# A change to a kernel

A Trainium2 kernel in raw Bass. Each change is traced through the code before it is run; then its result is given, and at the end why.

## The inputs

From the reference program:

~~~python
kernel_name = 'mk_conv_seq_d1_conv_nchw128_3d322e'
~~~

The reference program's inputs, by name, type and shape:

~~~text
x: float32 [32, 128, 56, 56]
L0_conv_w1: float32 [128, 128, 3, 3]
L0_conv_alpha1: float32 [1]
L0_conv_gamma1: float32 [128]
L0_conv_beta1: float32 [128]
L0_conv_w2: float32 [128, 128, 3, 3]
L0_conv_alpha2: float32 [1]
L0_conv_gamma2: float32 [128]
L0_conv_beta2: float32 [128]
~~~

## The kernel

This version passes the check below. Parts that the changes do not touch are left out, as marked.

~~~python
from contextlib import ExitStack
import concourse.bass as bass
import numpy as np
from concourse import mybir
F32 = mybir.dt.float32
F32R = mybir.dt.float32r
BF16 = mybir.dt.bfloat16
ALU = mybir.AluOpType
ACT = mybir.ActivationFunctionType
BN_EPS = 1e-5
Q_MIN, Q_MAX = -4.0, 3.0
ROUND = 12582912.0
SCALE = 24.0
SLOTS = 10
XBUFS = 7
ARENA_XBUFS = 6
KEPT = 4
HALVED = 2
def residual_block(nc, x, w1, alpha1, gamma1, beta1, w2, alpha2, gamma2, beta2, out):
# ... lines 20 to 51 stand in the diff
    oi = out.rearrange("b c h w -> b c (h w)")
    y1_dram = nc.dram_tensor("conv1_spill", (SPILL, C, PIX), F32, kind="Internal").ap()
    y2_dram = nc.dram_tensor("conv2_spill", (SPILL, C, PIX), F32, kind="Internal").ap()
    with ExitStack() as ctx:
        def sb(name, shape, dt):
            return ctx.enter_context(nc.sbuf_tensor(name, shape, dt))
# ... lines 58 to 84 stand in the diff
        alpha = sb("alpha_s", [C, 2], F32)
        alpha_squared = sb("alpha_squared", [C, 2], F32)
# ... lines 87 to 93 stand in the diff
        psum = ctx.enter_context(nc.psum_tensor("conv_psum", [C, 8, 512], F32))
        w_raw = [slots[:, SLOTS - 1, W + k * C * TAPS:W + (k + 1) * C * TAPS] for k in range(2)]
        w_int = [slots[:, SLOTS - 2, W:W + C * SUMS // 2].bitcast(BF16),
                 nc.alloc_sbuf_tensor_at("w2_int", [C, SUMS * C], BF16,
                                         offset=w2_base + PIX * 4 - SUMS * C * 2)[:, :]]
# ... lines 99 to 110 left out
        w_int_ready = [sem("w1_int_ready"), sem("w2_int_ready")]
        transposed = sem("transposed")
        wT_ready = sem("wT_ready")
        x_landed = [sem(f"x_landed{b}") for b in range(2)]
        y1_landed = [sem(f"y1_landed{b}") for b in range(2)]
        y1_stored = [sem(f"y1_stored{b}") for b in range(2)]
# ... lines 117 to 127 stand in the diff
        chunk_done = sem("chunk_done")
        evac_done = sem("evac_done")
        squared = sem("squared")
        totalled = sem("totalled")
        shift_ready = sem("shift_ready")
# ... lines 133 to 135 left out
        res_landed = [sem(f"res_landed{b}") for b in range(XBUFS)]
        y2_landed = [sem(f"y2_landed{b}") for b in range(XBUFS)]
# ... lines 138 to 155 stand in the diff
        def two_of_four(p, r0, first):
            rows = slot(p, r0, r0 + WINO).rearrange("c (r n) -> c r n", n=4 * W)
# ... lines 158 to 162 left out
        def rows_of(ap):
            return ap.rearrange("c (r w) -> c r w", w=W)
        def window(plane, r0, r1):
            at = LEAD + r0 * PITCH
            return plane[:, at:at + (r1 - r0) * PITCH].rearrange("c (r w) -> c r w", w=PITCH)[:, :, 0:W]
        def run_length(rows):
            return (rows * PITCH - 1 + 1) // 2 * 2
        def run(plane, r0, r1, shift):
            at = LEAD + r0 * PITCH + shift
            return plane[:, at:at + run_length(r1 - r0)]
        def bank_run(bank, rows):
            return psum[:, bank, 0:run_length(rows)]
        def bank_rows(bank, rows):
            at = bank * 512 - min(bank, 1)
# ... lines 177 to 188 stand in the diff
            return psum[:, W_BANK[k][h], :].bitcast(BF16)
        def clip_taps(k):
# ... lines 191 to 212 left out
            return out_stored[j % XBUFS], 16 * sum(len(parts_of(i)) for i in range(j % XBUFS, j + 1, XBUFS))
        block = ctx.enter_context(nc.Block())
# ... lines 215 to 221 stand in the diff
            sp.dma_start(w_raw[0], w1.rearrange("o c a b -> o (c a b)")).then_inc(w_landed[0], 16)
            top = (WINO - 1) * W
            sp.dma_start(slot(0, WINO - 1, H), xi[0, :, top:PIX]).then_inc(x0_rest_landed, 16)
            sp.dma_start(slot(0, 0, WINO - 1), xi[0, :, 0:top]).then_inc(x0_top_landed, 16)
            sp.dma_start(slot(1), xi[1]).then_inc(x_landed[1], 16)
# ... lines 227 to 233 stand in the diff
                    sp.wait_ge(w_int_ready[1], 1)
                if old is not None:
                    squared_through(old)
                    sp.wait_ge(y1_stored[b], lot * 16 + 16)
                sp.dma_start(slot(m), dram_image(xi, m)).then_inc(x_landed[b], 16)
            def phase1_store(k, b, lot):
                squared_through(k)
                if not (isinstance(lot, int) and lot == 0):
                    sp.wait_ge(y1_stored[b], lot * 16)
                sp.dma_start(dram_image(y1_dram, k), slot(k)).then_inc(y1_stored[b], 16)
# ... lines 244 to 277 left out
            def load_residual(j):
                sp.dma_start(xbuf[j % XBUFS], xi[FINAL[j][1]]).then_inc(res_landed[j % XBUFS], 16)
# ... lines 280 to 300 stand in the diff
                    sp.wait_ge(added, PARTS_BEFORE[j + 1])
                    load_residual(j + XBUFS)
                if j + TURN < IMAGES and FINAL[j + TURN][2] is not None:
                    load_y2(j + TURN)
            for j in range(IMAGES - XBUFS, IMAGES):
                sp.wait_ge(*stored(j))
        @block.gpsimd
        def _(pool):
            nc.gpsimd.memset(minus_half[:, :], -0.5).then_inc(half_ready, 1)
            nc.gpsimd.memset(ident[:, :], 0.0).then_inc(ident_zeroed, 1)
# ... lines 311 to 332 stand in the diff
        def _(act):
            for k, v in enumerate((gamma1, beta1, gamma2, beta2)):
                act.dma_start(gb[:, k:k + 1], v.rearrange("(c n) -> c n", n=1)).then_inc(small_landed, 16)
            def take(k, h, first, end, plane, scale):
                n = end - first
                nc.scalar.activation(wT[k][:, first:end, :],
                                     w_bank(k, h)[:, plane * C:(plane + n) * C].rearrange("c (t o) -> c t o", o=C),
                                     ACT.Copy, scale=scale).then_inc(wT_ready, 1)
# ... lines 341 to 351 left out
            def take_w2(h):
# ... lines 353 to 356 left out
                if h == 1:
                    take(1, 1, 8, 9, 0, SCALE)
                    take(1, 1, 12, 18, 1, -SCALE / 6)
# ... lines 360 to 400 stand in the diff
                nc.scalar.activation(into, y, ACT.Square,
                                     bias=minus_shift[:, phase:phase + 1],
                                     accum_out=sums[b][:, col:col + 1]).then_inc(squared, 1)
            def relu(m, part):
# ... lines 405 to 488 stand in the diff
                    count = PARTS_BEFORE[j] + n + 1
# ... lines 490 to 495 left out
                    act.dma_start(oi[image][:, r0 * W:r1 * W], z).then_inc(out_stored[j % XBUFS], 16)
        @block.vector
        def _(dve):
            steps = [0]
            def link(ins):
                steps[0] += 1
                ins.then_inc(dve_step, 1)
                dve.wait_ge(dve_step, steps[0])
# ... lines 504 to 509 left out
            nc.vector.reciprocal(tiny[:, 2:4], alpha[:, :]).then_inc(alpha_ready, 1)
# ... lines 511 to 513 left out
            def stt(out, in0, scalar, in1):
                return nc.vector.scalar_tensor_tensor(out=out, in0=in0, scalar=scalar, in1=in1,
                                                      op0=ALU.mult, op1=ALU.add)
            def at_least(semaphore, count):
                if not (isinstance(count, int) and count == 0):
                    dve.wait_ge(semaphore, count)
            def q_of(j, n=1):
# ... lines 521 to 611 stand in the diff
                al = alpha[:, phase:phase + 1]
                gm, be = (gb[:, 2 * phase + k:2 * phase + k + 1] for k in range(2))
# ... lines 614 to 622 left out
                nc.vector.tensor_scalar(v, t, BN_EPS, None, ALU.add).then_inc(var_ready, 1)
# ... lines 624 to 626 left out
                dve.wait_ge(var_ready, phase + 1)
                dve.wait_ge(powed, phase + 1)
# ... lines 629 to 631 left out
                nc.vector.tensor_scalar(affine[:, phase, 1:2], minus_mean, affine[:, phase, 0:1], be,
# ... lines 633 to 643 stand in the diff
            integer_taps(0).then_inc(w_int_ready[0], 1)
            lo_direct(0, 0)
            dve.wait_ge(w_int_ready[0], 1)
            for n in range(SUM_OPS - 1):
                link(sum_taps(0, n))
# ... lines 649 to 691 stand in the diff
            for j, (p, _, spilled) in enumerate(FINAL):
# ... lines 693 to 697 left out
                for r0, r1 in parts_of(j):
                    z = slot(p, r0, r1)
                    nc.vector.scalar_tensor_tensor(out=z, in0=z, scalar=affine[:, 1, 0:1],
                                                   in1=xbuf[b][:, r0 * W:r1 * W],
                                                   op0=ALU.mult, op1=ALU.add).then_inc(added, 1)
        @block.tensor
        def _(pe):
            def transpose_lot(k, h):
                first, end = W_LOTS[k][h]
                for t in range(first, end):
# ... lines 708 to 744 stand in the diff
                    for half in range(2):
                        last = nc.tensor.matmul(bank_run(CHUNK_BANK[j], r1 - r0),
                                                w[:, kh * 3 + kw, :],
# ... lines 748 to 790 stand in the diff
    import concourse.bacc as bacc
# ... lines 792 to 794 left out
    for name in _INS:
        a = np.ascontiguousarray(inputs[name])
        arrays[f"in_{name}"] = a
        args.append(nc.dram_tensor(f"in_{name}", a.shape, mybir.dt.from_np(a.dtype), kind="ExternalInput").ap())
# ... lines 799 to 802 left out
~~~

## The check

Each version is built for the chip and then run in the instruction-level simulator with its race detector on. The run must end, and the outputs must be finite and agree with the reference within bounds. A version can fail by a data race, a semaphore race, a deadlock, NaN or inf, wrong values, a read of memory that it has not written, or a refusal by the build. The simulator fills memory that was never written with NaN and refuses most reads of bytes that still belong to an earlier tile.

## Change 1, to the kernel above

~~~diff
--- before.py
+++ after.py
@@ -20,32 +20,38 @@
     IMAGES, C, H, W = x.shape
     TAPS = w1.shape[2] * w1.shape[3]
     PIX = H * W
-    TILES = 9
+    GROUPS = 2
+    G_TILES = 5
+    TILES = GROUPS * G_TILES
     WINO = 4 * TILES
     N = TILES * W
-    CHUNKS = [(36, 43), (43, 50), (50, 56)]
+    CHUNKS = [(40, 48), (48, 56)]
     NC = len(CHUNKS)
     PITCH = W + 1
+    N_RUN = TILES * PITCH
+    N_SIZE = (N_RUN + 7) // 8 * 8
     LEAD = 1
     M = 6
     PAIRS = M // 2
-    M_BANK = range(M)
-    CHUNK_BANK = [6, 7, 6]
+    QUAD = 4
+    M_BANK = [2, 4, 6, 0, 4, 6]
+    CHUNK_BANK = [2, 3]
     D_ROWS = H - WINO + 1
     D_PLANE = LEAD + D_ROWS * PITCH + 1
-    V_PLANE = LEAD + M * TILES * PITCH
+    P_PLANE = (LEAD + 2 * TILES * PITCH + 7) // 8 * 8
+    D_SIZE = (D_PLANE + 7) // 8 * 8
     RELU_PARTS = [(WINO - 1, H), (0, WINO - 1)]
     NR = len(RELU_PARTS)
     SUMS = TAPS + 12
     WEIGHTS = TAPS + 15
     M_WEIGHT = [12, 15, 18, 21, 9, 6]
     NSQ = 3
-    SUM_COLS = 4 + NC
+    SUM_COLS = 4 + NC + 4
     COLS = SUM_COLS + NSQ
     SPILL = IMAGES - SLOTS
     STEPS = 2 * IMAGES
     AHEAD = 3
-    PADS = 2 * 4 + 2
+    PADS = 2 * (2 * PAIRS + 2) + 2
     LSQ_G = float(np.float32(1.0) / np.sqrt(np.float32(float(C * C * TAPS) * Q_MAX)))
     assert C == 128 and CHUNKS[0][0] == WINO and CHUNKS[-1][1] == H and SLOTS % 2 == 0 and SPILL % 2 == 0
     xi = x.rearrange("b c h w -> b c (h w)")
@@ -58,27 +64,33 @@
         def sem(name):
             return ctx.enter_context(nc.semaphore(name))
         slots = sb("slots", [C, SLOTS, W + PIX], F32)
-        AT = [0, PIX, 2 * PIX, 3 * PIX, 4 * PIX, 5 * PIX]
-        TEMPS = 5 * PIX + 2 * ((D_PLANE + 7) // 8 * 8)
-        size = TEMPS + 4 * N
-        assert WEIGHTS * C <= PIX and 6 * TILES * W <= PIX and V_PLANE <= PIX and size >= ARENA_XBUFS * PIX
+        AT_W, AT_D = 0, PIX
+        AT_QP = AT_D + 2 * D_SIZE + 2 * N_SIZE
+        AT_V = AT_QP + 6 * N
+        AT_P = AT_V + M * N
+        TEMPS = AT_P + 2 * PAIRS * P_PLANE
+        XBUF_AT = [AT_W, AT_QP + 6 * N - PIX, AT_V, AT_D, AT_P, TEMPS - PIX]
+        size = TEMPS + 2 * N_SIZE
+        assert WEIGHTS * C <= PIX and AT_D + PIX <= XBUF_AT[1] and 6 * N >= PIX
+        assert AT_P + PIX <= AT_P + 3 * P_PLANE <= TEMPS - PIX
         base = (nc.sbuf_base + 31) // 32 * 32
         sb("plane_arena", [C, size], F32)
         def placed(name, n, dt, start):
             return nc.alloc_sbuf_tensor_at(name, [C, n], dt, offset=base + start * 4)
-        w1T = nc.alloc_sbuf_tensor_at("w1T", [C, WEIGHTS, C], F32R, offset=base + AT[0] * 4)
+        w1T = nc.alloc_sbuf_tensor_at("w1T", [C, WEIGHTS, C], F32R, offset=base + AT_W * 4)
         w2_base = (nc.sbuf_base + 31) // 32 * 32
         sb("w2_arena", [C, PIX], F32)
         wT = [w1T, nc.alloc_sbuf_tensor_at("w2T", [C, WEIGHTS, C], F32R, offset=w2_base)]
-        q_rows = placed("q_rows", 4 * N, F32, AT[1])
-        p_rows = placed("p_rows", 2 * N, F32, AT[1] + 4 * N)
-        v_rows = placed("v_rows", M * N, F32, AT[2])
-        v_plane = [placed(f"v_{part}", V_PLANE, F32R, AT[3 + k]) for k, part in enumerate(("hi", "lo"))]
-        d_plane = [placed(f"d_{part}", D_PLANE, F32R, AT[5] + k * ((D_PLANE + 7) // 8 * 8))
-                   for k, part in enumerate(("hi", "lo"))]
-        m1, m3, d1, s1 = (placed(name, N, F32, TEMPS + k * N) for k, name in enumerate(("m1", "m3", "d1", "s1")))
-        xbuf = [placed(f"xbuf{b}", PIX, F32, b * PIX)[:, :] for b in range(ARENA_XBUFS)]
-        xbuf.insert(5, nc.alloc_sbuf_tensor_at("xbuf_w2", [C, PIX], F32, offset=w2_base)[:, :])
+        q_rows = placed("q_rows", 4 * N, F32, AT_QP)
+        p_rows = placed("p_rows", 2 * N, F32, AT_QP + 4 * N)
+        v_rows = placed("v_rows", M * N, F32, AT_V)
+        v_plane = [[placed(f"v{k}_{part}", P_PLANE, F32R, AT_P + (2 * k + h) * P_PLANE) for k in range(PAIRS)]
+                   for h, part in enumerate(("hi", "lo"))]
+        d_plane = [placed(f"d_{part}", D_PLANE, F32R, AT_D + h * D_SIZE) for h, part in enumerate(("hi", "lo"))]
+        m1, m3 = (placed(name, N_RUN, F32, AT_D + 2 * D_SIZE + k * N_SIZE) for k, name in enumerate(("m1", "m3")))
+        d1, s1 = (placed(name, N_RUN, F32, TEMPS + k * N_SIZE) for k, name in enumerate(("d1", "s1")))
+        xbuf = [placed(f"xbuf{b}", PIX, F32, XBUF_AT[b])[:, :] for b in range(ARENA_XBUFS)]
+        xbuf.append(nc.alloc_sbuf_tensor_at("xbuf_w2", [C, PIX], F32, offset=w2_base)[:, :])
         ident = sb("ident", [C, C], BF16)
         alpha_in = sb("alpha_in", [C, 2], F32)
         gb = sb("gamma_beta", [C, 4], F32)
@@ -87,7 +99,7 @@
         tiny = sb("tiny", [C, 16], F32)
         minus_half = sb("minus_half", [C, 1], F32)
         affine = sb("affine", [C, 2, 2], F32)
-        squares = sb("squares", [C, (H - WINO) * W], BF16)
+        squares = sb("squares", [C, 2 * N], BF16)
         sums = [sb(f"sums{b}", [C, COLS], F32) for b in range(2)]
         totals = sb("totals", [C, 2, COLS], F32)
         minus_shift = sb("minus_shift", [C, 2], F32)
@@ -117,11 +129,14 @@
         y2_stored = [sem(f"y2_stored{b}") for b in range(2)]
         qp_ready = sem("qp_ready")
         v_ready = sem("v_ready")
-        hi_ready = sem("hi_ready")
-        lo_ready = sem("lo_ready")
-        pool_lo_ready = sem("pool_lo_ready")
+        hi_ready = [sem(f"hi{k}_ready") for k in range(PAIRS)]
+        lo_ready = [sem(f"lo{k}_ready") for k in range(PAIRS)]
+        direct_hi_ready = sem("direct_hi_ready")
+        direct_lo_ready = sem("direct_lo_ready")
         relu_ready = sem("relu_ready")
         m_done = sem("m_done")
+        outer_done = sem("outer_done")
+        outer_rows_ready = sem("outer_rows_ready")
         m_copied = sem("m_copied")
         sums_ready = sem("sums_ready")
         rows_ready = sem("rows_ready")
@@ -138,18 +153,17 @@
         added = sem("added")
         final_ready = sem("final_ready")
         out_stored = [sem(f"out_stored{b}") for b in range(XBUFS)]
-        HI = PAIRS + 1
-        LO = 1
-        PLO = 3
         SR = 6
         RR = 4
+        OR = 4
+        OD = 2
         def slot(p, r0=0, r1=H):
             a, b = (r0 + 1) * W, (r1 + 1) * W
             if isinstance(p, int):
                 return slots[:, p % SLOTS, a:b]
             return slots[:, bass.ds(p % SLOTS, 1), a:b].rearrange("c s n -> c (s n)")
         def every_fourth(p, r0):
-            return slot(p, 0, WINO).rearrange("c (r four w) -> c r four w", four=4, w=W)[:, :, r0, :]
+            return slot(p, 0, WINO).rearrange("c (g r four w) -> c g r four w", g=GROUPS, four=4, w=W)[:, :, :, r0, :]
         def outer_two(p):
             rows = slot(p, 0, WINO).rearrange("c (r four w) -> c r four w", four=4, w=W)
             return rows[:, :, 0:4:3, :]
@@ -177,12 +191,22 @@
             flat = psum.rearrange("c b n -> c (b n)")[:, at:at + rows * PITCH]
             col = min(bank, 1)
             return flat.rearrange("c (r w) -> c r w", w=PITCH)[:, :, col:col + W]
+        def group_rows(bank):
+            return psum[:, bank:bank + GROUPS, 0:G_TILES * PITCH].rearrange("c g (r w) -> c g r w", w=PITCH)[:, :, :, 0:W]
+        G_RUN = run_length(G_TILES)
+        def group_runs(bank):
+            return psum[:, bank:bank + GROUPS, 0:G_RUN]
+        def grouped(ap):
+            return ap.rearrange("c (g n) -> c g n", g=GROUPS)[:, :, 0:G_RUN]
+        def rows_in_group(ap, grp):
+            return ap[:, grp * G_TILES * PITCH:(grp + 1) * G_TILES * PITCH].rearrange(
+                "c (r w) -> c r w", w=PITCH)[:, :, 0:W]
         def pair_window(half, k):
-            return window(v_plane[half], 2 * k * TILES, 2 * (k + 1) * TILES)
+            return window(v_plane[half][k], 0, 2 * TILES)
         def pair_rows(k):
             return rows_of(v_rows[:, 2 * k * N:2 * (k + 1) * N])
         W_LOTS = [[(0, 8), (8, 9), (9, 17), (17, SUMS)], [(0, 8), (8, 16), (16, SUMS)]]
-        W_BANK = [[0, 1, 2, 3], [6, 7, 0]]
+        W_BANK = [[0, 1, 4, 5], [2, 3, 0]]
         EXPLICIT = 10
         TAKES = 6
         def w_bank(k, h):
@@ -215,7 +239,7 @@
         @block.sync
         def _(sp):
             def squared_through(g):
-                sp.wait_ge(squared, g * NSQ + NSQ)
+                sp.wait_ge(squared, g * NSQ + (NSQ + 1))
             for k, a in enumerate((alpha1, alpha2)):
                 sp.dma_start(alpha_in[:, k:k + 1], a.rearrange("(a n) -> a n", a=1).to_broadcast([C, 1])
                              ).then_inc(alpha_landed, 16)
@@ -227,7 +251,7 @@
             sp.dma_start(w_raw[1], w2.rearrange("o c a b -> o (c a b)")).then_inc(w_landed[1], 16)
             sp.dma_start(slot(2), xi[2]).then_inc(x_landed[0], 16)
             def phase1_load(m, b, old=None, lot=None):
-                sp.wait_ge(v_ready, (m - 2) * PAIRS + PAIRS)
+                sp.wait_ge(qp_ready, (m - 2) * 2 + 2)
                 if isinstance(m, int) and m == SLOTS - 2:
                     sp.wait_ge(wT_ready, TAKES)
                 if isinstance(m, int) and m == SLOTS - 1:
@@ -280,21 +304,22 @@
             def load_y2(j):
                 sp.wait_ge(*stored(j - TURN))
                 sp.dma_start(slot(FINAL[j][0]), y2_dram[FINAL[j][2]]).then_inc(y2_landed[j % XBUFS], 16)
-            sp.wait_ge(m_done, IMAGES * M + 1)
+            sp.wait_ge(m_done, IMAGES * QUAD + 1)
             load_residual(0)
             sp.wait_ge(v_ready, STEPS * PAIRS)
             load_residual(1)
-            sp.wait_ge(lo_ready, STEPS * LO)
-            sp.wait_ge(pool_lo_ready, STEPS * PLO)
+            for k in range(PAIRS):
+                sp.wait_ge(lo_ready[k], STEPS)
             load_residual(2)
+            sp.wait_ge(chunk_done, STEPS * NC)
+            sp.wait_ge(sums_ready, STEPS * SR - 2)
+            load_residual(3)
+            sp.wait_ge(m_done, STEPS * QUAD)
+            load_residual(4)
             for b in range(2):
                 sp.wait_ge(y2_stored[b], 16 * (SPILL // 2))
-            sp.wait_ge(chunk_done, STEPS * NC)
-            sp.wait_ge(m_done, STEPS * M)
-            load_residual(3)
-            load_residual(4)
+            sp.wait_ge(outer_done, STEPS * OD)
             load_residual(5)
-            sp.wait_ge(sums_ready, STEPS * SR)
             load_residual(6)
             for j in range(IMAGES):
                 if j + XBUFS < IMAGES:
@@ -311,22 +336,26 @@
             pool.wait_ge(ident_zeroed, 1)
             nc.gpsimd.affine_select(out=ident[:, :], in_=ident[:, :], compare_op=ALU.not_equal, fill=1.0, base=0,
                                     pattern=[[-1, C]], channel_multiplier=1).then_inc(ident_ready, 1)
-            for plane in (*v_plane, *d_plane):
+            for plane in (*v_plane[0], *v_plane[1], *d_plane):
                 nc.gpsimd.memset(plane[:, 0:LEAD].bitcast(F32), 0.0).then_inc(pads_ready, 1)
                 rows = (plane.shape[1] - LEAD) // PITCH
                 nc.gpsimd.memset(plane[:, LEAD:LEAD + rows * PITCH].rearrange("c (r w) -> c r w", w=PITCH)
                                  [:, :, W:PITCH].bitcast(F32), 0.0).then_inc(pads_ready, 1)
             for plane in d_plane:
                 nc.gpsimd.memset(plane[:, D_PLANE - 1:D_PLANE].bitcast(F32), 0.0).then_inc(pads_ready, 1)
-            def lo_of_pairs(g):
-                for k in range(PAIRS):
-                    pool.wait_ge(hi_ready, g * HI + (k + 2))
-                    nc.gpsimd.tensor_tensor(pair_window(1, k), pair_rows(k), pair_window(0, k).bitcast(F32),
-                                            ALU.subtract).then_inc(pool_lo_ready, 1)
+            def lo_of_pair(g, k):
+                pool.wait_ge(hi_ready[k], g + 1)
+                nc.gpsimd.tensor_tensor(pair_window(1, k), pair_rows(k), pair_window(0, k).bitcast(F32),
+                                        ALU.subtract).then_inc(lo_ready[k], 1)
             pool.wait_ge(half_ready, 1)
             for k in range(2):
-                with pool.Fori(k * IMAGES, (k + 1) * IMAGES) as g:
-                    lo_of_pairs(g)
+                lo_of_pair(k * IMAGES, 0)
+                lo_of_pair(k * IMAGES, 1)
+                with pool.Fori(k * IMAGES, (k + 1) * IMAGES - 1) as g:
+                    lo_of_pair(g, 2)
+                    lo_of_pair(g + 1, 0)
+                    lo_of_pair(g + 1, 1)
+                lo_of_pair((k + 1) * IMAGES - 1, 2)
                 pool.wait_ge(var_ready, k + 1)
                 nc.gpsimd.tensor_tensor(tiny[:, 1:2], tiny[:, 0:1], minus_half[:, :], ALU.pow).then_inc(powed, 1)
         @block.scalar
@@ -360,41 +389,46 @@
                     take(1, 1, 18, 19, 7, SCALE / 24)
                 if h == 2:
                     take(1, 2, 19, 24, 0, SCALE / 24)
-            def hi_pairs(g, pairs=range(PAIRS)):
-                for k in pairs:
-                    act.wait_ge(v_ready, g * PAIRS + (k + 1))
-                    if not (isinstance(g, int) and g == 0):
-                        act.wait_ge(m_done, g * M + (2 * k + 2 - M))
-                    nc.scalar.copy(pair_window(0, k), pair_rows(k)).then_inc(hi_ready, 1)
+            def hi_pair(g, k):
+                act.wait_ge(v_ready, g * PAIRS + (k + 1))
+                if not (isinstance(g, int) and g == 0):
+                    if k < 2:
+                        act.wait_ge(m_done, g * QUAD + (2 * k + 2 - QUAD))
+                    else:
+                        act.wait_ge(outer_done, g * OD)
+                nc.scalar.copy(pair_window(0, k), pair_rows(k)).then_inc(hi_ready[k], 1)
             def hi_direct(g, p):
                 if not (isinstance(g, int) and g == 0):
                     act.wait_ge(chunk_done, g * NC)
                 nc.scalar.copy(window(d_plane[0], 0, D_ROWS),
-                               rows_of(slot(p + SLOTS, WINO - 1))).then_inc(hi_ready, 1)
+                               rows_of(slot(p + SLOTS, WINO - 1))).then_inc(direct_hi_ready, 1)
             def take_m(g, j):
                 if not (isinstance(g, int) and g == 0):
                     act.wait_ge(sums_ready, g * SR + (2 * j + 2 - SR))
-                act.wait_ge(m_done, g * M + (2 * j + 1))
-                nc.scalar.copy(rows_of((m1, m3)[j][:, :]), bank_rows(M_BANK[2 * j], TILES)).then_inc(m_copied, 1)
+                act.wait_ge(m_done, g * QUAD + (2 * j + 1))
+                nc.scalar.copy(grouped((m1, m3)[j][:, :]), group_runs(M_BANK[2 * j])).then_inc(m_copied, 1)
             def take_chunk(g, p, b, j):
                 r0, r1 = CHUNKS[j]
                 col = 4 + j
                 act.wait_ge(chunk_done, g * NC + (j + 1))
                 nc.scalar.activation(rows_of(slot(p + SLOTS, r0, r1)), bank_rows(CHUNK_BANK[j], r1 - r0), ACT.Identity,
                                      accum_out=sums[b][:, col:col + 1]).then_inc(evac_done, 1)
-            def square(g, p, b, phase, part):
-                if not (isinstance(g, int) and g * NSQ + part == 0):
-                    act.wait_ge(squared, g * NSQ + part)
+            def square(g, p, b, phase, part, last=False):
+                order = (g * NSQ + part - 1 if part else g * NSQ - 1) + (part == 2 and not last) + 1
+                if part == 0 and isinstance(g, int) and g % IMAGES == 0:
+                    order = g * NSQ
+                if not (isinstance(order, int) and order == 0):
+                    act.wait_ge(squared, order)
                 if part == 0:
                     act.wait_ge(evac_done, g * NC + NC)
-                    y, n = slot(p + SLOTS, WINO, H), (H - WINO) * W
+                    y, n = slot(p + 2 * SLOTS, WINO, H), (H - WINO) * W
                     into = squares[:, 0:n]
                 elif part == 1:
-                    act.wait_ge(rows_ready, g * RR + 2)
+                    act.wait_ge(rows_ready, g * RR + RR)
                     y, n = two_of_four(p + SLOTS, 0, 1), 2 * N
                     into = squares[:, 0:n].rearrange("c (r n) -> c r n", n=2 * W)
                 else:
-                    act.wait_ge(rows_ready, g * RR + RR)
+                    act.wait_ge(outer_rows_ready, g * OR + OR)
                     y, n = outer_two(p + SLOTS), 2 * N
                     into = squares[:, 0:n].rearrange("c (r two w) -> c r two w", two=2, w=W)
                 col = SUM_COLS + part
@@ -405,84 +439,90 @@
                 y = slot(m + SPILL, *RELU_PARTS[part])
                 nc.scalar.activation(y, y, ACT.Relu, bias=affine[:, 0, 1:2],
                                      scale=affine[:, 0, 0:1]).then_inc(relu_ready, 1)
-            def step(g, p, b, phase, first=False, second=False, last=False, input_ready=None, relu_next=None):
+            def step(g, p, b, phase, first=False, last=False, input_ready=None, relu_next=None):
+                take_m(g, 0)
+                hi_pair(g, 2)
                 if not last:
-                    input_ready()
-                    hi_direct(g + 1, p + 1)
-                take_chunk(g, p, b, NC - 1)
-                take_m(g, 0)
-                if second:
-                    act.wait_ge(shift_ready, phase + 1)
-                if not first:
-                    square(g - 1, p + (SLOTS - 1), 1 - b, phase, 0)
+                    hi_pair(g + 1, 0)
                 take_m(g, 1)
                 if not first:
-                    square(g - 1, p + (SLOTS - 1), 1 - b, phase, 1)
                     square(g - 1, p + (SLOTS - 1), 1 - b, phase, 2)
                 if not last:
-                    hi_pairs(g + 1)
+                    hi_pair(g + 1, 1)
                 if relu_next is not None:
                     relu_next()
                 if not last:
                     if not first:
                         act.wait_ge(totalled, g)
-                    for j in range(NC - 1):
-                        take_chunk(g + 1, p + 1, 1 - b, j)
-            def finish_phase(g, p, b, phase):
-                for part in range(NSQ):
-                    square(g, p, b, phase, part)
+                    take_chunk(g + 1, p + 1, 1 - b, 0)
+                square(g, p, b, phase, 1)
+                if not last:
+                    take_chunk(g + 1, p + 1, 1 - b, 1)
+                    if input_ready is not None:
+                        input_ready()
+                        hi_direct(g + 2, p + 2)
+                    square(g + 1, p + 1, 1 - b, phase, 0)
+                if last:
+                    square(g, p, b, phase, 2, last=True)
             def phase1(n, b, lot, **kind):
                 def x_ready():
-                    act.wait_ge(x_landed[1 - b], lot * 16 + 16)
+                    act.wait_ge(x_landed[b], lot * 16 + 16)
                 step(n, n, b, 0, input_ready=x_ready, **kind)
             act.wait_ge(x0_rest_landed, 16)
             hi_direct(0, 0)
             take_w1()
-            hi_pairs(0)
-            for j in range(NC - 1):
+            hi_pair(0, 0)
+            hi_pair(0, 1)
+            for j in range(NC):
                 take_chunk(0, 0, 0, j)
+            act.wait_ge(x_landed[1], 16)
+            hi_direct(1, 1)
+            act.wait_ge(shift_ready, 1)
+            square(0, 0, 0, 0, 0)
             phase1(0, 0, 0, first=True)
-            phase1(1, 1, 0, second=True)
+            phase1(1, 1, 1)
             with act.Fori(1, (IMAGES - 2) // 2) as i:
                 for b in range(2):
-                    phase1(i * 2 + b, b, i)
-            phase1(IMAGES - 2, 0, (IMAGES - 2) // 2)
+                    phase1(i * 2 + b, b, i + b)
+            step(IMAGES - 2, IMAGES - 2, 0, 0)
             step(IMAGES - 1, IMAGES - 1, 1, 0, last=True)
-            finish_phase(IMAGES - 1, IMAGES - 1, 1, 0)
             for h in range(3):
                 take_w2(h)
-            def phase2(m, b, first=False, second=False, last=False, landed=None):
+            def phase2(m, b, first=False, last=False, landed=None, more=True):
                 def relu_next():
                     if landed is not None:
                         act.wait_ge(y1_landed[b], landed * 16)
                     for part in range(NR):
                         relu(m + 2, part)
                 def relu_over():
-                    act.wait_ge(relu_ready, m * NR + 2 * NR)
-                step(m + IMAGES, m + SPILL, b, 1, first, second, last, relu_over,
-                     None if isinstance(m, int) and m >= IMAGES - 2 else relu_next)
+                    act.wait_ge(relu_ready, m * NR + 3 * NR)
+                step(m + IMAGES, m + SPILL, b, 1, first, last, relu_over if more else None,
+                     relu_next if more else None)
             act.wait_ge(affine_ready, 1)
             relu(0, 0)
             act.wait_ge(relu_ready, 1)
             hi_direct(IMAGES, SPILL)
             relu(0, 1)
+            hi_pair(IMAGES, 0)
             relu(1, 0)
+            hi_pair(IMAGES, 1)
             relu(1, 1)
-            hi_pairs(IMAGES, (0,))
-            take_chunk(IMAGES, SPILL, 0, 0)
-            hi_pairs(IMAGES, (1, 2))
-            take_chunk(IMAGES, SPILL, 0, 1)
+            for j in range(NC):
+                take_chunk(IMAGES, SPILL, 0, j)
+            act.wait_ge(relu_ready, 2 * NR)
+            hi_direct(IMAGES + 1, SPILL + 1)
+            act.wait_ge(shift_ready, 2)
+            square(IMAGES, SPILL, 0, 1, 0)
             phase2(0, 0, first=True)
-            phase2(1, 1, second=True)
+            phase2(1, 1)
             with act.Fori(1, (SLOTS - 2) // 2) as i:
                 for b in range(2):
                     phase2(i * 2 + b, b)
             with act.Fori((SLOTS - 2) // 2, (IMAGES - 2) // 2) as i:
                 for b in range(2):
                     phase2(i * 2 + b, b, landed=i - ((SLOTS - 2) // 2 - 1))
-            phase2(IMAGES - 2, 0)
-            phase2(IMAGES - 1, 1, last=True)
-            finish_phase(STEPS - 1, SPILL + IMAGES - 1, 1, 1)
+            phase2(IMAGES - 2, 0, more=False)
+            phase2(IMAGES - 1, 1, last=True, more=False)
             act.wait_ge(affine_ready, 2)
             for j, (p, image, _) in enumerate(FINAL):
                 for n, (r0, r1) in enumerate(parts_of(j)):
@@ -521,91 +561,91 @@
                 return q_rows[:, :].rearrange("c (i f) -> c i f", f=4 * W)[:, :, j * W:(j + n) * W]
             def p_of(j):
                 return p_rows[:, :].rearrange("c (i f) -> c i f", f=2 * W)[:, :, j * W:(j + 1) * W]
-            def make_qp(g, p):
+            def make_front(g, p, between=None):
+                v = [rows_of(v_rows[:, k * N:(k + 1) * N]) for k in range(M)]
                 at_least(v_ready, g * PAIRS)
                 stt(q_rows[:, :], slot(p, -1, WINO - 1), -4.0, slot(p, 1, WINO + 1)).then_inc(qp_ready, 1)
+                dve.wait_ge(qp_ready, g * 2 + 1)
+                at_least(lo_ready[0], g)
+                nc.vector.tensor_tensor(v[0], q_of(2), q_of(1), ALU.add)
+                nc.vector.tensor_tensor(v[1], q_of(2), q_of(1), ALU.subtract).then_inc(v_ready, 1)
+                if between is not None:
+                    between()
                 nc.vector.tensor_tensor(p_rows[:, :].rearrange("c (i f) -> c i f", f=2 * W), two_of_four(p, 0, 2),
                                         two_of_four(p, 0, 0), ALU.subtract).then_inc(qp_ready, 1)
-            def make_v(g):
-                v = [rows_of(v_rows[:, k * N:(k + 1) * N]) for k in range(M)]
-                dve.wait_ge(qp_ready, g * 2 + 1)
-                if not (isinstance(g, int) and g == 0):
-                    dve.wait_ge(pool_lo_ready, g * PLO - 2)
-                nc.vector.tensor_tensor(v[0], q_of(2), q_of(1), ALU.add)
-                nc.vector.tensor_tensor(v[1], q_of(2), q_of(1), ALU.subtract).then_inc(v_ready, 1)
                 dve.wait_ge(qp_ready, g * 2 + 2)
-                if not (isinstance(g, int) and g == 0):
-                    dve.wait_ge(pool_lo_ready, g * PLO - 1)
+                at_least(lo_ready[1], g)
                 stt(v[2], p_of(0), 2.0, p_of(1))
                 stt(v[3], p_of(0), -2.0, p_of(1)).then_inc(v_ready, 1)
-                at_least(pool_lo_ready, g * PLO)
+            def make_outer(g):
+                at_least(lo_ready[2], g)
                 both = v_rows[:, 4 * N:6 * N].rearrange("c (two r w) -> c r two w", two=2, w=W)
                 q4 = q_rows[:, :].rearrange("c (i four w) -> c i four w", four=4, w=W)
                 nc.vector.tensor_tensor(both, q4[:, :, 2:4, :], q4[:, :, 0:2, :], ALU.subtract).then_inc(v_ready, 1)
             def lo_direct(g, p):
-                dve.wait_ge(hi_ready, g * HI + 1)
+                dve.wait_ge(direct_hi_ready, g + 1)
                 nc.vector.tensor_tensor(window(d_plane[1], 0, D_ROWS), rows_of(slot(p, WINO - 1)),
                                         window(d_plane[0], 0, D_ROWS).bitcast(F32),
-                                        ALU.subtract).then_inc(lo_ready, 1)
-            m2, m3_bank, m4, m0, m5 = (bank_rows(M_BANK[k], TILES) for k in (1, 2, 3, 4, 5))
+                                        ALU.subtract).then_inc(direct_lo_ready, 1)
+            m2, m3_banks, m4 = (group_runs(M_BANK[k]) for k in (1, 2, 3))
+            d, s = grouped(d1[:, :]), grouped(s1[:, :])
             def first_difference(g):
-                at_least(rows_ready, g * RR)
+                at_least(outer_rows_ready, g * OR)
                 dve.wait_ge(m_copied, g * 2 + 1)
-                dve.wait_ge(m_done, g * M + 2)
-                nc.vector.tensor_tensor(rows_of(d1[:, :]), rows_of(m1[:, :]), m2, ALU.subtract).then_inc(sums_ready, 1)
-                nc.vector.tensor_tensor(rows_of(s1[:, :]), rows_of(m1[:, :]), m2, ALU.add).then_inc(sums_ready, 1)
+                dve.wait_ge(m_done, g * QUAD + 2)
+                nc.vector.tensor_tensor(d, grouped(m1[:, :]), m2, ALU.subtract).then_inc(sums_ready, 1)
+                nc.vector.tensor_tensor(s, grouped(m1[:, :]), m2, ALU.add).then_inc(sums_ready, 1)
             def second_difference(g):
                 dve.wait_ge(m_copied, g * 2 + 2)
-                dve.wait_ge(m_done, g * M + 4)
-                nc.vector.tensor_tensor(m3_bank, rows_of(m3[:, :]), m4, ALU.subtract).then_inc(sums_ready, 1)
-            def second_sum(g):
+                dve.wait_ge(m_done, g * QUAD + 4)
+                nc.vector.tensor_tensor(m3_banks, grouped(m3[:, :]), m4, ALU.subtract).then_inc(sums_ready, 1)
                 dve.wait_ge(sums_ready, g * SR + 3)
-                nc.vector.tensor_tensor(m4, rows_of(m3[:, :]), m4, ALU.add).then_inc(sums_ready, 1)
-            def rows_out(g, p, b):
-                d, s = rows_of(d1[:, :]), rows_of(s1[:, :])
-                d2, s2 = m3_bank, m4
-                def row(r, in0, scalar, in1):
-                    nc.vector.scalar_tensor_tensor(out=every_fourth(p, r), in0=in0, scalar=scalar, in1=in1,
-                                                   op0=ALU.mult, op1=ALU.add,
-                                                   accum_out=sums[b][:, r:r + 1]).then_inc(rows_ready, 1)
-                row(1, d2, 2.0, d)
+                nc.vector.tensor_tensor(m4, grouped(m3[:, :]), m4, ALU.add).then_inc(sums_ready, 1)
+            def row(g, p, b, r, bank, scalar, in1, ready):
+                for grp in range(GROUPS):
+                    col = r + grp * (4 + NC)
+                    in0 = psum[:, bank + grp, 0:G_TILES * PITCH].rearrange("c (r w) -> c r w", w=PITCH)[:, :, 0:W]
+                    nc.vector.scalar_tensor_tensor(out=every_fourth(p, r)[:, grp, :, :], in0=in0, scalar=scalar,
+                                                   in1=rows_in_group(in1, grp), op0=ALU.mult, op1=ALU.add,
+                                                   accum_out=sums[b][:, col:col + 1]).then_inc(ready, 1)
+            def inner_rows(g, p, b):
+                row(g, p, b, 1, M_BANK[2], 2.0, d1, rows_ready)
                 dve.wait_ge(sums_ready, g * SR + 4)
-                row(2, s2, 4.0, s)
-                dve.wait_ge(rows_ready, g * RR + 1)
-                stt(d, d2, 8.0, d).then_inc(sums_ready, 1)
-                dve.wait_ge(rows_ready, g * RR + 2)
-                stt(s, s2, 1.0, s).then_inc(sums_ready, 1)
-                dve.wait_ge(m_done, g * M + 5)
-                dve.wait_ge(sums_ready, g * SR + 6)
-                row(0, m0, 1.0, s)
-                dve.wait_ge(m_done, g * M + M)
-                row(3, m5, 1.0, d)
-            def add_totals(g, b, phase):
-                dve.wait_ge(squared, g * NSQ + NSQ)
+                row(g, p, b, 2, M_BANK[3], 4.0, s1, rows_ready)
+                dve.wait_ge(rows_ready, g * RR + RR)
+                stt(s, m4, 1.0, s).then_inc(sums_ready, 1)
+                stt(d, m3_banks, 8.0, d).then_inc(sums_ready, 1)
+            def outer_row(g, p, b, j):
+                dve.wait_ge(outer_done, g * OD + (j + 1))
+                dve.wait_ge(sums_ready, g * SR + (SR - 1 + j))
+                row(g, p, b, (0, 3)[j], M_BANK[QUAD + j], 1.0, (s1, d1)[j], outer_rows_ready)
+            def add_totals(g, b, phase, last=False):
+                dve.wait_ge(squared, g * NSQ + (NSQ if last else NSQ + 1))
                 at_least(totalled, g)
                 nc.vector.tensor_tensor(totals[:, phase, :], totals[:, phase, :], sums[b][:, :],
                                         ALU.add).then_inc(totalled, 1)
             def find_shift(g, phase):
-                dve.wait_ge(rows_ready, g * RR + RR)
-                link(nc.vector.reduce_sum(tiny[:, 13:14], sums[0][:, 0:4], mybir.AxisListType.X))
-                nc.vector.tensor_scalar(minus_shift[:, phase:phase + 1], tiny[:, 13:14], -1.0 / (WINO * W), None,
+                dve.wait_ge(evac_done, g * NC + NC)
+                link(nc.vector.reduce_sum(tiny[:, 13:14], sums[0][:, 4:4 + NC], mybir.AxisListType.X))
+                nc.vector.tensor_scalar(minus_shift[:, phase:phase + 1], tiny[:, 13:14], -1.0 / ((H - WINO) * W), None,
                                         ALU.mult).then_inc(shift_ready, 1)
-            def step(g, p, b, phase, first=False, input_ready=None):
+            def step(g, p, b, phase, first=False, last=False, input_ready=None):
+                first_difference(g)
+                second_difference(g)
+                inner_rows(g, p, b)
+                if not first and not last:
+                    add_totals(g - 1, 1 - b, phase)
+                if not last:
+                    make_outer(g + 1)
                 if input_ready is not None:
                     input_ready()
-                    make_qp(g + 1, p + 1)
-                    lo_direct(g + 1, p + 1)
-                    make_v(g + 1)
-                first_difference(g)
-                second_difference(g)
-                if not first and input_ready is not None:
+                    make_front(g + 2, p + 2, lambda: outer_row(g, p, b, 0))
+                    lo_direct(g + 2, p + 2)
+                else:
+                    outer_row(g, p, b, 0)
+                outer_row(g, p, b, 1)
+                if last:
                     add_totals(g - 1, 1 - b, phase)
-                second_sum(g)
-                rows_out(g, p, b)
-                if input_ready is None:
-                    add_totals(g - 1, 1 - b, phase)
-                if first:
-                    find_shift(g, phase)
             def batchnorm_affine(phase):
                 dve.wait_ge(totalled, IMAGES * (phase + 1))
                 n = float(IMAGES * PIX)
@@ -633,11 +673,8 @@
                                         ALU.mult, ALU.add).then_inc(affine_ready, 1)
             def phase1(n, b, lot, first=False):
                 def x_ready():
-                    dve.wait_ge(x_landed[1 - b], lot * 16 + 16)
-                step(n, n, b, 0, first, x_ready)
-            def first_planes(g, p):
-                make_qp(g, p)
-                make_v(g)
+                    dve.wait_ge(x_landed[b], lot * 16 + 16)
+                step(n, n, b, 0, first, input_ready=x_ready)
             dve.wait_ge(w_landed[0], 16)
             link(clip_taps(0))
             link(round_taps(0))
@@ -649,43 +686,53 @@
             sum_taps(0, SUM_OPS - 1).then_inc(w_int_ready[0], 1)
             dve.wait_ge(zeros_ready, 2)
             dve.wait_ge(x0_top_landed, 16)
-            first_planes(0, 0)
+            make_front(0, 0)
+            make_outer(0)
+            dve.wait_ge(x_landed[1], 16)
+            make_front(1, 1)
+            find_shift(0, 0)
+            lo_direct(1, 1)
             phase1(0, 0, 0, first=True)
             dve.wait_ge(w_landed[1], 16)
             link(clip_taps(1))
-            phase1(1, 1, 0)
+            phase1(1, 1, 1)
             link(round_taps(1))
             phase1(2, 0, 1)
             integer_taps(1).then_inc(w_int_ready[1], 1)
             dve.wait_ge(w_int_ready[1], 1)
             for n in range(3, EXPLICIT):
-                phase1(n, n % 2, n // 2)
+                phase1(n, n % 2, n // 2 + n % 2)
                 if n - 3 < SUM_OPS - 1:
                     link(sum_taps(1, n - 3))
                 if n - 3 == SUM_OPS - 1:
                     sum_taps(1, n - 3).then_inc(w_int_ready[1], 1)
             with dve.Fori(EXPLICIT // 2, (IMAGES - 2) // 2) as i:
                 for b in range(2):
-                    phase1(i * 2 + b, b, i)
-            phase1(IMAGES - 2, 0, (IMAGES - 2) // 2)
-            step(IMAGES - 1, IMAGES - 1, 1, 0)
-            add_totals(IMAGES - 1, 1, 0)
+                    phase1(i * 2 + b, b, i + b)
+            step(IMAGES - 2, IMAGES - 2, 0, 0)
+            step(IMAGES - 1, IMAGES - 1, 1, 0, last=True)
+            add_totals(IMAGES - 1, 1, 0, last=True)
             batchnorm_affine(0)
             def phase2(m, b, first=False):
                 def relu_over():
-                    dve.wait_ge(relu_ready, m * NR + 2 * NR)
-                step(m + IMAGES, m + SPILL, b, 1, first, relu_over)
+                    dve.wait_ge(relu_ready, m * NR + 3 * NR)
+                step(m + IMAGES, m + SPILL, b, 1, first, input_ready=relu_over)
             lo_direct(IMAGES, SPILL)
             dve.wait_ge(relu_ready, NR)
-            first_planes(IMAGES, SPILL)
+            make_front(IMAGES, SPILL)
+            make_outer(IMAGES)
+            dve.wait_ge(relu_ready, 2 * NR)
+            make_front(IMAGES + 1, SPILL + 1)
+            find_shift(IMAGES, 1)
+            lo_direct(IMAGES + 1, SPILL + 1)
             phase2(0, 0, first=True)
             phase2(1, 1)
             with dve.Fori(1, (IMAGES - 2) // 2) as i:
                 for b in range(2):
                     phase2(i * 2 + b, b)
-            phase2(IMAGES - 2, 0)
-            step(STEPS - 1, SPILL + IMAGES - 1, 1, 1)
-            add_totals(STEPS - 1, 1, 1)
+            step(STEPS - 2, SPILL + IMAGES - 2, 0, 1)
+            step(STEPS - 1, SPILL + IMAGES - 1, 1, 1, last=True)
+            add_totals(STEPS - 1, 1, 1, last=True)
             batchnorm_affine(1)
             dve.wait_ge(affine_ready, 2)
             back = [0] * XBUFS
@@ -708,37 +755,44 @@
                     last = nc.tensor.transpose(w_bank(k, h)[:, (t - first) * C:(t - first + 1) * C],
                                                w_int[k][:, t * C:(t + 1) * C], ident[:, :])
                 last.then_inc(transposed, 1)
-            def products(g, w):
-                first_step = isinstance(g, int) and g == 0
-                for k in range(M):
-                    if k == 0:
-                        pe.wait_ge(pool_lo_ready, g * PLO + 1)
-                        if not first_step:
-                            pe.wait_ge(m_copied, g * 2 - 1)
-                    if k == 2:
-                        pe.wait_ge(pool_lo_ready, g * PLO + 2)
-                    if k == 4:
-                        pe.wait_ge(pool_lo_ready, g * PLO + 3)
-                    if not first_step:
-                        if k in (1, 2, 3):
-                            pe.wait_ge(sums_ready, g * SR - (0, 4, 1, 0)[k])
-                        if k in (4, 5):
-                            pe.wait_ge(rows_ready, g * RR - (5 - k))
+            def product(g, w, k):
+                for grp in range(GROUPS):
                     for kw in range(3):
                         for half in range(2):
-                            last = nc.tensor.matmul(bank_run(M_BANK[k], TILES),
+                            r0 = (k % 2) * TILES + grp * G_TILES
+                            last = nc.tensor.matmul(bank_run(M_BANK[k] + grp, G_TILES),
                                                     w[:, M_WEIGHT[k] + kw, :],
-                                                    run(v_plane[half], k * TILES, (k + 1) * TILES, kw - 1),
-                                                    start=(kw == 0 and half == 0), stop=(kw == 2 and half == 1))
-                    last.then_inc(m_done, 1)
+                                                    run(v_plane[half][k // 2], r0, r0 + G_TILES, kw - 1),
+                                                    start=(kw == 0 and half == 0),
+                                                    stop=(kw == 2 and half == 1))
+                return last
+            def inner_products(g, w):
+                first_step = isinstance(g, int) and g == 0
+                for k in range(QUAD):
+                    if k == 0:
+                        pe.wait_ge(lo_ready[0], g + 1)
+                        pe.wait_ge(evac_done, g * NC + NC)
+                    if k == 2:
+                        pe.wait_ge(lo_ready[1], g + 1)
+                    if not first_step:
+                        if k == 1:
+                            pe.wait_ge(outer_rows_ready, g * OR - 2)
+                        if k == 2:
+                            pe.wait_ge(outer_rows_ready, g * OR)
+                        if k == 3:
+                            pe.wait_ge(sums_ready, g * SR)
+                    product(g, w, k).then_inc(m_done, 1)
+            def outer_products(g, w):
+                pe.wait_ge(lo_ready[2], g + 1)
+                for j in range(2):
+                    pe.wait_ge(sums_ready, g * SR + (2, SR)[j])
+                    product(g, w, QUAD + j).then_inc(outer_done, 1)
             taps = sorted(((kh, kw) for kh in range(3) for kw in range(3)), key=lambda t: t != (1, 1))
             def chunk(g, j, w):
                 if j == 0:
-                    pe.wait_ge(lo_ready, g * LO + 1)
-                    if not (isinstance(g, int) and g == 0):
-                        pe.wait_ge(evac_done, g * NC)
-                if j == 2:
-                    pe.wait_ge(evac_done, g * NC + 1)
+                    pe.wait_ge(direct_lo_ready, g + 1)
+                    if not (isinstance(g, int) and g % IMAGES == 0):
+                        pe.wait_ge(m_copied, g * 2 - 1)
                 for n, (kh, kw) in enumerate(taps):
                     r0 = CHUNKS[j][0] + kh - 1
                     r1 = min(H, CHUNKS[j][1] + kh - 1)
@@ -748,43 +802,47 @@
                                                 run(d_plane[half], r0 - WINO + 1, r1 - WINO + 1, kw - 1),
                                                 start=(n == 0 and half == 0), stop=(n == TAPS - 1 and half == 1))
                 last.then_inc(chunk_done, 1)
-            def convolve(g, w, after_chunk=None):
+            def chunks(g, w):
                 for j in range(NC):
                     chunk(g, j, w)
-                    if after_chunk is not None:
-                        after_chunk(j)
-                products(g, w)
-            def rest_of_w1(j):
-                if j == 0:
-                    pe.wait_ge(w_int_ready[0], 2)
-                    transpose_lot(0, 2)
-                    transpose_lot(0, 3)
-                if j == NC - 1:
-                    pe.wait_ge(wT_ready, TAKES)
-            def second_weights():
-                pe.wait_ge(w_int_ready[1], 2)
-                pe.wait_ge(evac_done, IMAGES * NC)
-                pe.wait_ge(m_copied, IMAGES * 2 - 1)
-                for h in range(3):
-                    transpose_lot(1, h)
-                pe.wait_ge(wT_ready, 2 * TAKES)
+            def convolve(g, w):
+                inner_products(g, w)
+                chunks(g + 1, w)
+                outer_products(g, w)
             pe.wait_ge(ident_ready, 1)
             pe.wait_ge(w_int_ready[0], 1)
             transpose_lot(0, 0)
             transpose_lot(0, 1)
             pe.wait_ge(wT_ready, 2)
             pe.wait_ge(pads_ready, PADS)
-            convolve(0, wT[0], rest_of_w1)
+            chunk(0, 0, wT[0])
+            pe.wait_ge(w_int_ready[0], 2)
+            transpose_lot(0, 2)
+            transpose_lot(0, 3)
+            chunk(0, 1, wT[0])
+            pe.wait_ge(wT_ready, TAKES)
+            convolve(0, wT[0])
             convolve(1, wT[0])
-            with pe.Fori(1, IMAGES // 2) as i:
+            with pe.Fori(1, IMAGES // 2 - 1) as i:
                 for b in range(2):
                     convolve(i * 2 + b, wT[0])
-            second_weights()
-            convolve(IMAGES, wT[1])
-            convolve(IMAGES + 1, wT[1])
-            with pe.Fori(IMAGES // 2 + 1, IMAGES) as i:
+            convolve(IMAGES - 2, wT[0])
+            inner_products(IMAGES - 1, wT[0])
+            outer_products(IMAGES - 1, wT[0])
+            pe.wait_ge(w_int_ready[1], 2)
+            pe.wait_ge(m_copied, IMAGES * 2 - 1)
+            transpose_lot(1, 0)
+            transpose_lot(1, 1)
+            pe.wait_ge(sums_ready, IMAGES * SR)
+            transpose_lot(1, 2)
+            pe.wait_ge(wT_ready, 2 * TAKES)
+            chunks(IMAGES, wT[1])
+            with pe.Fori(IMAGES // 2, IMAGES - 1) as i:
                 for b in range(2):
                     convolve(i * 2 + b, wT[1])
+            convolve(STEPS - 2, wT[1])
+            inner_products(STEPS - 1, wT[1])
+            outer_products(STEPS - 1, wT[1])
 _INS = ["x", "L0_conv_w1", "L0_conv_alpha1", "L0_conv_gamma1", "L0_conv_beta1",
         "L0_conv_w2", "L0_conv_alpha2", "L0_conv_gamma2", "L0_conv_beta2"]
 def kernel(**inputs):
~~~

### Trace

1. The diff, in order.
- Constants: two groups of five tiles, WINO 40, CHUNKS (40,48) and (48,56), NC 2. M_BANK is [2,4,6,0,4,6], two banks each; CHUNK_BANK is [2,3]; PADS, SUM_COLS and COLS change.
- Arena: three hi and three lo pair planes; m1 and m3 beside d_plane; d1 and s1 at TEMPS; xbuf places.
- `squares` becomes 2*N wide.
- Semaphores: lists `hi_ready` and `lo_ready`, `direct_hi_ready`, `direct_lo_ready`, `outer_done`, `outer_rows_ready`; SR, RR, OR, OD.
- View helpers for groups; W_BANK.
- sync: `squared_through` adds one; load and residual waits change.
- gpsimd: pads for eight planes; lo pairs rotated over images.
- scalar: `hi_pair`, `take_m`, `square` with a computed `order`, `step`, prologues.
- vector: `make_front`, `make_outer`, `row`, `outer_row`, totals, shift, `step`, drivers.
- tensor: `product`, `inner_products`, `outer_products`, `chunks`, drivers.

2. Are the plane runs in bounds? PITCH is 57. P_PLANE is (1+1140+7)//8*8 = 1144. The furthest pair read has r0 = 15, kw = 2: start 1+855+1 = 857, length 284, end 1141. Padded rows are (1144-1)//57 = 20, so the pad at 1140 is zeroed. D_PLANE is 1+17*57+1 = 971; chunk 1, kh = 1, kw = 2 starts at 1+513+1 = 515, length 456, end 971. The last element has its own memset. Pool makes 8*2+2 = 18 pad increments and PADS = 2*8+2 = 18. This closes.

3. Does a product fit a PSUM bank? `bank_run(M_BANK[k] + grp, G_TILES)` is 284 fp32 columns, and a chunk is 456 columns. The Trainium skill's PSUM page allows 512 per matmul output. Each group's first matmul carries `start=(kw == 0 and half == 0)` in its own bank, so neither group clears the other.

4. Are the vector operands legal? `nc.vector.tensor_tensor(d, grouped(m1[:, :]), m2, ALU.subtract)` has one SBUF input and one PSUM input; `m3_banks` with m3 and m4, and `row` with in1 from d1 or s1, likewise. The PSUM page permits at most one tensor input from PSUM, so each passes. The 284 columns written per group include all that `rows_in_group` reads: the last is 4*57+55 = 283.

5. Bank reuse in step 0. m1 goes to banks 2 and 3 after `pe.wait_ge(evac_done, g * NC + NC)`, that is 2, when both chunks have been evacuated. Chunk 0 of image 1 needs `m_copied` of 1, so m1 is out. m0 reuses banks 4 and 5 behind sums_ready 2, after both reads of raw m2. m5 reuses 6 and 7 behind sums_ready 6; the increments are d, s, m3, m4, s, d, so the sixth is the last read of those banks. Row 1's read came earlier, closed by `dve.wait_ge(rows_ready, g * RR + RR)`: two inner rows times two groups is 4. This closes.

6. Does the start-up reach step 0? ACT runs hi_direct(0), the weights, hi_pair(0,0), hi_pair(0,1) and both chunks of image 0, then hi_direct(1,1). DVE runs make_front(0), make_outer(0), then make_front(1), whose pair-0 write needs `lo_ready[0]` of 1. Pool's prologue gives that from hi_pair(0,0). make_front(1) also needs `lo_ready[1]` of 1, given by lo_of_pair(0,1). Then find_shift waits evac_done 2 and increments shift_ready. ACT passes `act.wait_ge(shift_ready, 1)` and issues `square(0, 0, 0, 0, 0)`. Nothing blocks here.

7. Squares: the order of issue on ACT. After `square(0, part 0)`, `step(0, first=True)` skips the part-2 square of the previous image, issues `square(g, p, b, phase, 1)`, and ends with `square(g + 1, p + 1, 1 - b, phase, 0)`. Step 1 issues (0,2), (1,1), (2,0). So the sequence and its place are (0,0) 1st, (0,1) 2nd, (1,0) 3rd, (0,2) 4th, (1,1) 5th, (2,0) 6th, (1,2) 7th. The only printed increment is `.then_inc(squared, 1)` on the square itself, one per call.

8. What does each wait for? `order = (g * NSQ + part - 1 if part else g * NSQ - 1) + (part == 2 and not last) + 1`, with NSQ 3.
- (0,0): the override gives 0, no wait.
- (0,1): 0+0+1 = 1; one square earlier. Agrees.
- (0,2): 1+1+1 = 3; three earlier. Agrees.
- (1,1): 3+0+1 = 4; four earlier. Agrees.
- (1,2): 4+1+1 = 6; six earlier. Agrees.
- last (L,2): 3L+1+0+1 = 3L+2; agrees with 3L+2 earlier.
- (1,0): 3*1-1+0+1 = 3; only two squares, (0,0) and (0,1), precede it.

The trailing `+ 1` cancels the `- 1` of the part-0 branch. In general (g,0) needs 3g-1 and waits for 3g.

9. Could another instruction supply the third increment? The next square in issue order after (1,0) is (0,2), which is behind this wait on ACT's own queue. The override `if part == 0 and isinstance(g, int) and g % IMAGES == 0` covers only g = 0 and g = IMAGES; here g = 1. Sync and vector only wait on `squared` in printed lines; the omitted pieces are not shown to increment it. ACT therefore waits for an increment that its own following instruction would produce. The Trainium skill's debugging page names an unsatisfiable wait as a cause of hangs.

10. How does it spread? ACT stops at the end of step 0, so step 1's `take_m(1, 0)` and `hi_pair(1, 2)` never run. PE computes m1 of image 1, then lacks later copies; DVE waits at `m_copied` of 3 in first_difference(1); sync waits for `squared`. No engine clears ACT's wait. A middle step, (7,0), would have the same defect: order 21 with 20 preceding.

11. Remaining counts. `squared_through(g)` waits 3g+4, and (g,2) is the (3g+4)th square: consistent. `add_totals` uses the same, with 3L+3 for the last image: consistent. So the other consumers describe the sequence of step 7, and only the part-0 wait contradicts it.

12. Weighing. Steps 2 to 6 find no earlier failure through step 0. The wait of step 8 is unmet on every schedule, at the third square. The forecast is a hang, with ACT waiting on itself at squared >= 3 while the value stays at 2.

Verdict before the run: it deadlocks (chance of passing: 3 in 100).

### Result

The version deadlocked.

~~~text
DeadlockException: Deadlock detected!
simulate(): machine quiescent with 41 timeline(s) still parked — deadlock:
  core 0 I-2165: parked on SemWait { wait: SyncWait { sync_type: semaphore, id: 139, ant_name: Some("m_copied"), wait_mode: sem_ge_imm, wait_value: Some(3), wait_reg: None }, receive_overhead_ns: 11 }
  core 0 I-3932: parked on SemWait { wait: SyncWait { sync_type: semaphore, id: 139, ant_name: Some("m_copied"), wait_mode: sem_ge_imm, wait_value: Some(3), wait_reg: None }, receive_overhead_ns: 29 }
~~~

## Trying a fix

Step 8 of the trace found this: `square(1, 0)` waits for `squared` of 3 after two squares. ACT stops there, so `take_m(1, 0)` never makes the third `m_copied`, on which both printed instructions are parked. The part-0 branch must yield 3g-1.

~~~diff
--- before.py
+++ after.py
@@ -415,5 +415,5 @@
                                      accum_out=sums[b][:, col:col + 1]).then_inc(evac_done, 1)
             def square(g, p, b, phase, part, last=False):
-                order = (g * NSQ + part - 1 if part else g * NSQ - 1) + (part == 2 and not last) + 1
+                order = (g * NSQ + part - 1 if part else g * NSQ - 2) + (part == 2 and not last) + 1
                 if part == 0 and isinstance(g, int) and g % IMAGES == 0:
                     order = g * NSQ
~~~

Part 0 now waits for 3g-1, exactly the squares issued before it, so the shared `squares` buffer stays ordered. Parts 1 and 2 keep 3g+1, 3g+3 and the last 3L+2, and the override still serves g = 0 and IMAGES. Later steps run for the first time: the printed waits recount, but left-out residual, store and weight code could hide a second fault. Chance of passing: 83 in 100.

The patched version passed the check.

The patched version passed, so the wait of 3g-1 can be met and no second fault that the check can see was behind it; it was not run on a chip. The patch cures the fault. Part 0 still waits for every square issued before it, so no order over `squares` is lost, and the rotation of the change stays whole. The override for g = 0 and IMAGES needs no mending.

## Why change 1 failed

A wait on a count that only the same engine supplies may ask for at most the increments issued before it. The change moved part 0 of image g ahead of part 2 of image g-1, which leaves 3g-1 before it. Earlier the parts ran in order, image by image, and `g * NSQ + part` was exactly the number of squares before each.

A chip would hang too (not run): the count follows from the code, and the Trainium skill's debugging page lists an unsatisfiable semaphore wait as a cause of hangs.

The trace in hindsight. The forecast was right. Step 8 decided it, and step 9 shut out other printed increments.

Step 10 is too short on PE. "PE computes m1 of image 1, then lacks later copies" leaves out that all four inner products of image 1 can finish (`outer_rows_ready` 2 and 4 and `sums_ready` 6 are met in step 0). PE then stops at `chunk(2, 0)`, which wants `m_copied` of 3, as `first_difference(1)` does on DVE. "sync waits for `squared`" in the same step is a guess: the order of loads and stores is in left-out lines, and a load of image 5 would wait for `qp_ready` of 8.

The step 11 counts hold, and the patched version, which leaves them alone, passed.

To carry over. When a change reorders same-engine instructions chained by a running semaphore count, write out their issue order and compare each wait with the number of increments before it, for every branch of the formula and an ordinary trip as well as the first.
